# Semaphore waits on the Pool queue around the 32-partition residual subtraction of x, in a two-layer CIN kernel with split fp32r matmuls

A Trainium2 kernel in raw Bass, reviewed for correctness before it was run.

## The reference

~~~python
import numpy as np
import jax
import jax.numpy as jnp
def _softmax(x, axis=-1):
    return jax.nn.softmax(x, axis=axis)
def _gelu(x):
    return jax.nn.gelu(x, approximate=True)
def _silu(x):
    return jax.nn.silu(x)
def _sigmoid(x):
    return jax.nn.sigmoid(x)
def _layernorm(x, axis=-1, eps=1e-5):
    m = jnp.mean(x, axis=axis, keepdims=True)
    v = jnp.var(x, axis=axis, keepdims=True)
    return (x - m) / jnp.sqrt(v + eps)
def _scatter_add(tgt, idx, src, axis=0):
    return tgt.at[idx].add(src)
def _segment_sum(src, seg, n):
    return jax.ops.segment_sum(src, seg, n)
kernel_name = 'mk_rec_standalone_d1_rec_cafcfc'
def setup_inputs(seed: int = 0):
    np.random.seed(seed)
    _w = jnp.asarray
    def _rec_inputs():
        import jax
        import jax.numpy as jnp
        _rk = jax.random.key(seed)
        r_cin_inputs = 7.22013e-05 + 1.00017 * jax.random.normal(jax.random.fold_in(_rk, 1), (1024, 32, 64), jnp.float32)
        return r_cin_inputs
    r_cin_inputs = _rec_inputs()
    def _L0_rec_setup():
        import jax, jax.numpy as jnp
        import numpy as np
        FIELD = 32
        DIM = 64
        LAYER_SIZE = (128, 128)
        def _cin(x, weights, biases):
            B, F, D = x.shape
            hidden = x
            finals = []
            n_layers = len(weights)
            for i, (w, b) in enumerate(zip(weights, biases)):
                size = w.shape[0]
                z = jnp.einsum('bhd,bfd->bhfd', hidden, x).reshape(B, hidden.shape[1] * F, D)
                y = jnp.einsum('bcd,oc->bod', z, w) + b[None, :, None]
                y = jax.nn.relu(y)
                if i != n_layers - 1:
                    hidden, direct = (y[:, :size // 2, :], y[:, size // 2:, :])
                else:
                    direct = y
                finals.append(direct)
            return jnp.concatenate(finals, axis=1).sum(-1)
        key = jax.random.key(seed)
        ks = jax.random.split(key, 5)
        B = 4096
        x = jax.random.normal(ks[0], (B, FIELD, DIM), dtype=jnp.float32)
        field_nums = [FIELD]
        params = {}
        for i, size in enumerate(LAYER_SIZE):
            in_ch = field_nums[-1] * field_nums[0]
            fan = 1.0 / np.sqrt(in_ch)
            params[f'w{i}'] = jax.random.uniform(ks[1 + 2 * i % 4], (size, in_ch), minval=-fan, maxval=fan, dtype=jnp.float32)
            params[f'b{i}'] = jax.random.uniform(ks[2 + 2 * i % 4], (size,), minval=-fan, maxval=fan, dtype=jnp.float32)
            field_nums.append(size // 2)
        return {'cin_inputs': x, 'w0': params['w0'], 'b0': params['b0'], 'w1': params['w1'], 'b1': params['b1']}
    _L0_rec_all = _L0_rec_setup()
    _L0_rec_in = {k: v for k, v in _L0_rec_all.items() if k in ('w0', 'b0', 'w1', 'b1', )}
    del _L0_rec_all
    return {
        "r_cin_inputs": r_cin_inputs,
        "L0_rec_w0": _L0_rec_in["w0"],
        "L0_rec_b0": _L0_rec_in["b0"],
        "L0_rec_w1": _L0_rec_in["w1"],
        "L0_rec_b1": _L0_rec_in["b1"],
    }
def reference(r_cin_inputs, L0_rec_w0, L0_rec_b0, L0_rec_w1, L0_rec_b1):
    import jax
    import jax.numpy as jnp
    def _L0_rec_ref(cin_inputs, w0, b0, w1, b1):
        import jax, jax.numpy as jnp
        import numpy as np
        FIELD = 32
        DIM = 64
        LAYER_SIZE = (128, 128)
        def _cin(x, weights, biases):
            B, F, D = x.shape
            hidden = x
            finals = []
            n_layers = len(weights)
            for i, (w, b) in enumerate(zip(weights, biases)):
                size = w.shape[0]
                z = jnp.einsum('bhd,bfd->bhfd', hidden, x).reshape(B, hidden.shape[1] * F, D)
                y = jnp.einsum('bcd,oc->bod', z, w) + b[None, :, None]
                y = jax.nn.relu(y)
                if i != n_layers - 1:
                    hidden, direct = (y[:, :size // 2, :], y[:, size // 2:, :])
                else:
                    direct = y
                finals.append(direct)
            return jnp.concatenate(finals, axis=1).sum(-1)
        return _cin(cin_inputs, [w0, w1], [b0, b1])
    y = _L0_rec_ref(r_cin_inputs, L0_rec_w0, L0_rec_b0, L0_rec_w1, L0_rec_b1)
    return y
_drawn_inputs = setup_inputs
def setup_inputs(seed=0):
    import zlib
    import numpy as np
    out = dict(_drawn_inputs(seed))
    spreads = {}
    factors = {}
    for name, (base, spread) in spreads.items():
        noise = np.random.default_rng([zlib.crc32(name.encode()), seed]).standard_normal(out[name].shape)
        drawn = base * np.exp(spread * noise) if base else spread * noise
        out[name] = jnp.asarray(drawn.astype(out[name].dtype))
    for name, factor in factors.items():
        out[name] = (out[name] * factor).astype(out[name].dtype)
    return out
~~~

## The kernel before

This version failed with a data race:

~~~text
RaceCondition: Serialization hazard (Pool instruction with Q7 core 0 reading SBUF partitions 32-47 then Pool instruction with Q7 core 2 reading SBUF partitions 32-47): the earlier instruction is Pool instruction #6 and engine Pool is only synchronized with Pool instructions through #4 when the current instruction issues; two Q7 cores both reading, or both writing, the same 16 SBUF partitions at the same time can corrupt data and hang the Pool engine (seen on trn2 hardware). Make the Pool engine wait for the earlier instruction's completion before it issues the current one.
Earlier instruction:
I-2011 :  PL TensorTensor wait:S[s_xh]>=1 out=[dt.float32r@x_parts_set+65536:[[2048, 32], [1, 1024]]] in=[dt.float32@x_row_set+32768:[[1024, 32], [1, 1024]], dt.float32@x_parts_set+65536:[[2048, 32], [1, 1024]]] op=AluOpType.subtract  update:S[s_xl]++1
Current instruction:
I-2013 :  PL TensorTensor wait:S[s_sq]>=2 out=[dt.float32r@sql_set:[[256, 128], [1, 256]]] in=[dt.float32@sq_set:[[256, 128], [1, 256]], dt.float32@sqh_set:[[256, 128], [1, 256]]] op=AluOpType.subtract  update:S[s_sql]++1
~~~

~~~python
from contextlib import ExitStack
import concourse.bass as bass
from concourse import mybir
ALU = mybir.AluOpType
ACT = mybir.ActivationFunctionType
F32 = mybir.dt.float32
F32R = mybir.dt.float32r
AX_X = mybir.AxisListType.X
P = 128
QUAD = 32
BATCH, FIELD, DIM = 1024, 32, 64
SIZE = 128
HID = SIZE // 2
COLS = BATCH * DIM
BANK = 512
C = 2 * BANK
NCHUNK = COLS // C
BPC = C // DIM
CQ = C // 4
T1 = 4
T2 = HID * FIELD // P
LOADED = 8
NCAST = T2 - LOADED
RING2, RING1 = 4, 2
CAST = [t for t in range(T2) if not 1 <= t <= LOADED]
TILE2 = [m // 2 + 1 if m % 2 == 0 else CAST[m // 2] for m in range(T2)]
POOL, DVE, NATIVE = "pool", "dve", "native"
KIND1 = [POOL, POOL, POOL, POOL]
KIND2 = [POOL, DVE, POOL, NATIVE, POOL, DVE, POOL, NATIVE,
         POOL, DVE, POOL, NATIVE, POOL, DVE, POOL, NATIVE]
L1_BEFORE = {0: 0, 2: 1, 4: 2, 6: 3}
STEPS = []
for _pos in range(T2):
    if _pos in L1_BEFORE:
        STEPS.append((1, L1_BEFORE[_pos]))
    STEPS.append((2, _pos))
RELU2_AFTER, XS_AFTER, SQ_AFTER, RELU1_AFTER = 1, 2, 3, 13
RED1_AFTER, RED2_AFTER = 2, 4
SQ_BEFORE_L1 = 3
SUB_LAG = 2
CAST_AHEAD = 4
def kind(step):
    return (KIND1 if step[0] == 1 else KIND2)[step[1]]
def split_before(step):
    kinds = KIND1 if step[0] == 1 else KIND2
    return sum(k != NATIVE for k in kinds[:step[1]])
def subs_before(step, who):
    kinds = KIND1 if step[0] == 1 else KIND2
    return sum(k == who for k in kinds[:step[1]])
NSPLIT1 = sum(k != NATIVE for k in KIND1)
NSPLIT2 = sum(k != NATIVE for k in KIND2)
def wait(eng, sem, value):
    if isinstance(value, int) and value <= 0:
        return
    eng.wait_ge(sem, value)
def build(nc, x2, w1a, w1b, wsq, w2, sel, bias, out_direct, out_top):
    with ExitStack() as ctx:
        def sb(name, shape, dt=F32):
            return ctx.enter_context(nc.sbuf_tensor(name, shape, dt))
        def ps(name, shape):
            return ctx.enter_context(nc.psum_tensor(name, shape, F32))
        def sem(name):
            return ctx.enter_context(nc.semaphore(name))
        x_row = sb("x_row", [P, C])
        x_rot = sb("x_rot", [P, 2, LOADED, C])
        x_pack = sb("x_pack", [P, CQ])
        x_parts = sb("x_parts", [2 * QUAD, 2, C], F32R)
        z1, z1h, z1l = sb("z1", [P, RING1, C]), sb("z1h", [P, RING1, C], F32R), sb("z1l", [P, RING1, C], F32R)
        z2, z2h, z2l = sb("z2", [P, RING2, C]), sb("z2h", [P, RING2, C], F32R), sb("z2l", [P, RING2, C], F32R)
        sq, sqh, sql = sb("sq", [P, CQ]), sb("sqh", [P, CQ], F32R), sb("sql", [P, CQ], F32R)
        hidden = sb("hidden", [P, 2, C])
        direct = sb("direct", [P, C // 2])
        top = sb("top", [P, C])
        sum_direct = sb("sum_direct", [P, BATCH // 2])
        sum_top = sb("sum_top", [P, BATCH])
        w1h, w1l = sb("w1h", [P, T1, SIZE], F32R), sb("w1l", [P, T1, SIZE], F32R)
        w2h, w2l = sb("w2h", [P, T2, SIZE], F32R), sb("w2l", [P, T2, SIZE], F32R)
        wqh, wql = sb("wqh", [P, SIZE], F32R), sb("wql", [P, SIZE], F32R)
        natives = [p for p in range(T2) if KIND2[p] == NATIVE]
        w2n = sb("w2n", [P, max(1, len(natives)), SIZE])
        select = sb("select", [2 * QUAD, NCAST, P], F32R)
        biases = sb("biases", [P, 2])
        raw_w2 = x_rot[:, 1, 0:2, :].rearrange("p a (t o) -> p (a t) o", o=SIZE)
        raw_w1a = x_rot[:, 1, 2, 0:T1 * SIZE].rearrange("p (t o) -> p t o", o=SIZE)
        raw_w1b = x_rot[:, 1, 3, 0:T1 * SIZE].rearrange("p (t o) -> p t o", o=SIZE)
        raw_wsq = x_rot[:, 1, 4, 0:SIZE]
        raw_sel = x_rot[0:2 * QUAD, 1, 5, :].rearrange("p (t o) -> p t o", o=P)
        folded_w1 = x_rot[:, 1, 6, 0:T1 * SIZE].rearrange("p (t o) -> p t o", o=SIZE)
        y1 = ps("y1", [P, C])
        y2 = ps("y2", [P, C])
        cast = ps("cast", [P, 2, C])
        s_weights = sem("s_weights")
        s_folded = sem("s_folded")
        s_whigh = sem("s_whigh")
        s_wready = sem("s_wready")
        s_row = sem("s_row")
        s_pack = sem("s_pack")
        s_rot = [[sem(f"s_rot{par}_{t}") for t in range(LOADED)] for par in range(2)]
        s_xh = sem("s_xh")
        s_xl = sem("s_xl")
        s_cast = sem("s_cast")
        s_prod = {1: sem("s_prod1"), 2: sem("s_prod2")}
        s_high = {1: sem("s_high1"), 2: sem("s_high2")}
        s_low = {(1, POOL): sem("s_low1p"), (2, POOL): sem("s_low2p"),
                 (1, DVE): sem("s_low1v"), (2, DVE): sem("s_low2v")}
        s_mm = {1: sem("s_mm1"), 2: sem("s_mm2")}
        s_sq = sem("s_sq")
        s_sql = sem("s_sql")
        s_sqmm = sem("s_sqmm")
        s_hidden = sem("s_hidden")
        s_direct = sem("s_direct")
        s_top = sem("s_top")
        s_red1 = sem("s_red1")
        s_red2 = sem("s_red2")
        s_out = sem("s_out")
        s_carry = sem("s_carry")
        z = {1: z1, 2: z2}
        zh = {1: z1h, 2: z2h}
        zl = {1: z1l, 2: z2l}
        ring = {1: RING1, 2: RING2}
        tiles = {1: T1, 2: T2}
        nsplit = {1: NSPLIT1, 2: NSPLIT2}
        NWHIGH = 5
        NWLOW = 3
        def chunk_of(c, layer):
            return c + 1 if layer == 1 else c
        def steps_of(l1, l2):
            return [s for s in STEPS if (l1 if s[0] == 1 else l2)]
        def each_round(eng, one_round):
            one_round(-1, 0, True, False)
            one_round(0, 0, True, True)
            one_round(1, 1, True, True)
            with eng.Fori(1, NCHUNK // 2 - 1) as pair:
                one_round(2 * pair, 0, True, True)
                one_round(2 * pair + 1, 1, True, True)
            one_round(NCHUNK - 2, 0, True, True)
            one_round(NCHUNK - 1, 1, False, True)
        def rot_source(t, col):
            rows = x2[t:t + 1, bass.ds(col, C)]
            return bass.AP(rows.tensor, rows.offset, [[8 * COLS, 4], [COLS, QUAD], [1, C]])
        def row_source(col):
            rows = x2[0:1, bass.ds(col, C)]
            return bass.AP(rows.tensor, rows.offset, [[4 * COLS, 4], [COLS, QUAD], [1, C]])
        def pack_source(col):
            rows = x2[0:1, bass.ds(col, C)]
            return bass.AP(rows.tensor, rows.offset, [[CQ, 4], [COLS, QUAD], [1, CQ]])
        block = ctx.enter_context(nc.Block())
        @block.sync
        def _(sp):
            def load_row(c):
                sp.dma_start(x_row[:, :], row_source(c * C)).then_inc(s_row, 16)
                sp.dma_start(x_pack[:, :], pack_source(c * C)).then_inc(s_pack, 16)
            def load_rot(c, par, t):
                sp.dma_start(x_rot[:, par, t - 1, :], rot_source(t, c * C)).then_inc(s_rot[par][t - 1], 16)
            load_row(0)
            for t in range(1, T1 + 1):
                load_rot(0, 0, t)
            sp.dma_start(biases[:, :], bias).then_inc(s_weights, 16)
            sp.dma_start(raw_w1a, w1a).then_inc(s_weights, 16)
            sp.dma_start(raw_w1b, w1b).then_inc(s_weights, 16)
            sp.dma_start(raw_wsq, wsq).then_inc(s_weights, 16)
            sp.dma_start(raw_sel, sel).then_inc(s_weights, 16)
            sp.dma_start(raw_w2, w2).then_inc(s_weights, 16)
            for t in range(T1 + 1, LOADED + 1):
                load_rot(0, 0, t)
            sp.wait_ge(s_wready, NWLOW)
            sp.wait_ge(s_whigh, NWHIGH)
            for t in range(1, LOADED + 1):
                load_rot(1, 1, t)
            def before_dma(sem, value):
                sp.wait_ge(sem, value)
                sp.sem_inc(s_carry, 1)
            def one_round(c, par, l1, l2):
                for layer, k in steps_of(l1, l2):
                    if layer == 2 and k % 2 == 0:
                        before_dma(s_prod[2], T2 * c + k + 1)
                        load_rot(c + 2, par, TILE2[k])
                    if layer == 1 and k == T1 - 1:
                        before_dma(s_prod[1], T1 * (c + 2))
                        before_dma(s_xl, c + 2)
                        before_dma(s_sq, 2 * (c + 2))
                        load_row(c + 2)
            one_round(-1, 1, True, False)
            one_round(0, 0, True, True)
            one_round(1, 1, True, True)
            with sp.Fori(1, NCHUNK // 2 - 1) as pair:
                one_round(2 * pair, 0, True, True)
                one_round(2 * pair + 1, 1, True, True)
            sp.wait_ge(s_red1, NCHUNK)
            sp.dma_start(out_direct, sum_direct[:, :]).then_inc(s_out, 16)
            sp.wait_ge(s_red2, NCHUNK)
            sp.dma_start(out_top, sum_top[:, :]).then_inc(s_out, 16)
            sp.wait_ge(s_out, 32)
        @block.tensor
        def _(pe):
            pe.wait_ge(s_whigh, NWHIGH)
            pe.wait_ge(s_wready, NWLOW)
            def spread(c, par, m):
                if m == 0:
                    wait(pe, s_xl, c + 1)
                wait(pe, s_prod[2], T2 * c + 2 * m - 2)
                for h in range(2):
                    mm = pe.matmul(cast[:, m % 2, h * BANK:(h + 1) * BANK], select[:, m, :],
                                   x_parts[:, par, h * BANK:(h + 1) * BANK], start=True, stop=True)
                mm.then_inc(s_cast, 1)
            def products(c, layer, k):
                step, y = (layer, k), (y1 if layer == 1 else y2)
                n = chunk_of(c, layer)
                slot = k % ring[layer]
                first, last = k == 0, k == tiles[layer] - 1
                if first and layer == 1:
                    wait(pe, s_hidden, 2 * n)
                    wait(pe, s_direct, 2 * n)
                if first and layer == 2:
                    wait(pe, s_top, n)
                if kind(step) == NATIVE:
                    pe.wait_ge(s_prod[layer], tiles[layer] * n + k + 1)
                    for h in range(2):
                        mm = pe.matmul(y[:, h * BANK:(h + 1) * BANK], w2n[:, natives.index(k), :],
                                       z[layer][:, slot, h * BANK:(h + 1) * BANK],
                                       start=first, stop=last, skip_group_check=True)
                    mm.then_inc(s_mm[layer], 1)
                    return
                wh, wl = (w1h, w1l) if layer == 1 else (w2h, w2l)
                pe.wait_ge(s_high[layer], nsplit[layer] * n + split_before(step) + 1)
                for w, part in ((wl, zh), (wh, zh), (wh, zl)):
                    if part is zl:
                        who = kind(step)
                        kinds = KIND1 if layer == 1 else KIND2
                        pe.wait_ge(s_low[layer, who], kinds.count(who) * n + subs_before(step, who) + 1)
                    for h in range(2):
                        mm = pe.matmul(y[:, h * BANK:(h + 1) * BANK], w[:, k, :],
                                       part[layer][:, slot, h * BANK:(h + 1) * BANK],
                                       start=first and w is wl, stop=last and part is zl,
                                       skip_group_check=True)
                mm.then_inc(s_mm[layer], 1)
            def squares(n):
                pe.wait_ge(s_sql, n + 1)
                for w, part in ((wql, sqh), (wqh, sqh), (wqh, sql)):
                    for g in range(4):
                        rows = slice(g * QUAD, (g + 1) * QUAD)
                        mm = pe.matmul(y1[:, g * CQ:(g + 1) * CQ], w[rows, :], part[rows, :],
                                       start=False, stop=False, skip_group_check=True,
                                       tile_position=(g * QUAD, 0))
                mm.then_inc(s_sqmm, 1)
            def one_round(c, par, l1, l2):
                for layer, k in steps_of(l1, l2):
                    if layer == 2:
                        m, odd = divmod(k + CAST_AHEAD, 2)
                        if odd and m < NCAST:
                            spread(c, par, m)
                        elif odd and l1:
                            spread(c + 1, 1 - par, m - NCAST)
                    if layer == 1 and k == SQ_BEFORE_L1:
                        squares(c + 1)
                    products(c, layer, k)
            one_round(-1, 1, True, False)
            for m in range(CAST_AHEAD // 2):
                spread(0, 0, m)
            one_round(0, 0, True, True)
            one_round(1, 1, True, True)
            with pe.Fori(1, NCHUNK // 2 - 1) as pair:
                one_round(2 * pair, 0, True, True)
                one_round(2 * pair + 1, 1, True, True)
            one_round(NCHUNK - 2, 0, True, True)
            one_round(NCHUNK - 1, 1, False, True)
        @block.scalar
        def _(act):
            act.wait_ge(s_weights, 96)
            act.activation(w2h[:, :, :], raw_w2, ACT.Copy).then_inc(s_whigh, 1)
            act.activation(wqh[:, :], raw_wsq, ACT.Copy).then_inc(s_whigh, 1)
            act.activation(select[:, :, :], raw_sel, ACT.Copy).then_inc(s_whigh, 1)
            for n, p in enumerate(natives):
                last = act.activation(w2n[:, n, :], raw_w2[:, p, :], ACT.Copy)
            last.then_inc(s_whigh, 1)
            act.wait_ge(s_folded, 2)
            act.activation(w1h[:, :, :], folded_w1, ACT.Copy).then_inc(s_whigh, 1)
            def relu_top(n):
                act.wait_ge(s_mm[2], T2 * (n + 1))
                wait(act, s_red2, n)
                act.activation(top[:, :], y2[:, :], ACT.Relu, bias=biases[:, 1:2]).then_inc(s_top, 1)
            def relu_layer1(n, par):
                act.wait_ge(s_mm[1], T1 * (n + 1))
                wait(act, s_prod[2], T2 * (n - 1))
                for half in range(2):
                    act.activation(hidden[half * HID:(half + 1) * HID, par, :], y1[0:HID, :],
                                   ACT.Relu, bias=biases[0:HID, 0:1]).then_inc(s_hidden, 1)
                wait(act, s_red1, n)
                for half in range(2):
                    act.activation(direct[half * HID:(half + 1) * HID, :],
                                   y1[HID:P, half * BANK:(half + 1) * BANK],
                                   ACT.Relu, bias=biases[HID:P, 0:1]).then_inc(s_direct, 1)
            def split_x(n, par):
                act.wait_ge(s_row, 16 * (n + 1))
                wait(act, s_cast, NCAST * (n - 1))
                act.activation(x_parts[:, par, :], x_row[0:2 * QUAD, :], ACT.Copy).then_inc(s_xh, 1)
            def square(n):
                act.wait_ge(s_pack, 16 * (n + 1))
                wait(act, s_sqmm, n)
                act.activation(sq[:, :], x_pack[:, :], ACT.Square).then_inc(s_sq, 1)
                act.activation(sqh[:, :], x_pack[:, :], ACT.Square).then_inc(s_sq, 1)
            def one_round(c, par, l1, l2):
                for layer, k in steps_of(l1, l2):
                    at = STEPS.index((layer, k))
                    if kind((layer, k)) != NATIVE:
                        n, slot = chunk_of(c, layer), k % ring[layer]
                        act.wait_ge(s_prod[layer], tiles[layer] * n + k + 1)
                        act.activation(zh[layer][:, slot, :], z[layer][:, slot, :], ACT.Copy)\
                           .then_inc(s_high[layer], 1)
                    if at == RELU2_AFTER and l2 and not (isinstance(c, int) and c == 0):
                        relu_top(c - 1)
                    if l2 and l1 and at == XS_AFTER:
                        split_x(c + 1, 1 - par)
                    if l2 and l1 and at == SQ_AFTER:
                        square(c + 1)
                    if l2 and l1 and at == RELU1_AFTER:
                        relu_layer1(c + 1, 1 - par)
            split_x(0, 0)
            square(0)
            one_round(-1, 1, True, False)
            relu_layer1(0, 0)
            one_round(0, 0, True, True)
            one_round(1, 1, True, True)
            with act.Fori(1, NCHUNK // 2 - 1) as pair:
                one_round(2 * pair, 0, True, True)
                one_round(2 * pair + 1, 1, True, True)
            one_round(NCHUNK - 2, 0, True, True)
            one_round(NCHUNK - 1, 1, False, True)
            relu_top(NCHUNK - 1)
        @block.gpsimd
        def _(pool):
            def low_x(n, par):
                rows = slice(QUAD, 2 * QUAD)
                pool.wait_ge(s_xh, n + 1)
                pool.tensor_tensor(x_parts[rows, par, :], x_row[rows, :],
                                   x_parts[rows, par, :].bitcast(F32), ALU.subtract).then_inc(s_xl, 1)
            def low_square(n):
                pool.wait_ge(s_sq, 2 * (n + 1))
                pool.tensor_tensor(sql[:, :], sq[:, :], sqh[:, :].bitcast(F32),
                                   ALU.subtract).then_inc(s_sql, 1)
            def one_round(c, par, l1, l2):
                for layer, k in steps_of(l1, l2):
                    at = STEPS.index((layer, k))
                    if kind((layer, k)) == POOL:
                        n, slot = chunk_of(c, layer), k % ring[layer]
                        pool.wait_ge(s_high[layer], nsplit[layer] * n + split_before((layer, k)) + 1)
                        pool.tensor_tensor(zl[layer][:, slot, :], z[layer][:, slot, :],
                                           zh[layer][:, slot, :].bitcast(F32), ALU.subtract)\
                            .then_inc(s_low[layer, POOL], 1)
                    if l1 and l2 and at == XS_AFTER:
                        low_x(c + 1, 1 - par)
                    if l1 and l2 and at == SQ_AFTER:
                        low_square(c + 1)
            low_x(0, 0)
            low_square(0)
            each_round(pool, one_round)
        @block.vector
        def _(dve):
            dve.wait_ge(s_weights, 96)
            dve.tensor_tensor(folded_w1[:, 0:3, :], raw_w1a[:, 0:3, :], raw_w1b[:, 0:3, :],
                              ALU.add).then_inc(s_folded, 1)
            dve.tensor_tensor(folded_w1[:, 3, :], raw_w1a[:, 3, :], raw_w1b[:, 3, :],
                              ALU.add).then_inc(s_folded, 1)
            dve.wait_ge(s_whigh, NWHIGH)
            dve.tensor_tensor(w2l[:, :, :], raw_w2, w2h[:, :, :].bitcast(F32),
                              ALU.subtract).then_inc(s_wready, 1)
            dve.tensor_tensor(wql[:, :], raw_wsq, wqh[:, :].bitcast(F32),
                              ALU.subtract).then_inc(s_wready, 1)
            dve.wait_ge(s_folded, 2)
            dve.tensor_tensor(w1l[:, :, :], folded_w1, w1h[:, :, :].bitcast(F32),
                              ALU.subtract).then_inc(s_wready, 1)
            def product(c, par, layer, k):
                n, slot = chunk_of(c, layer), k % ring[layer]
                wait(dve, s_mm[layer], tiles[layer] * n + k + 1 - ring[layer])
                if layer == 1:
                    lp = 1 - par
                    if k == 0:
                        wait(dve, s_row, 16 * (n + 1))
                    dve.wait_ge(s_rot[lp][k], loads(n, lp))
                    dve.tensor_tensor(z1[:, slot, :], x_row[:, :], x_rot[:, lp, k, :],
                                      ALU.mult).then_inc(s_prod[1], 1)
                    return
                if k == 0:
                    dve.wait_ge(s_hidden, 2 * (n + 1))
                if k % 2:
                    dve.wait_ge(s_cast, NCAST * n + k // 2 + 1)
                    x = cast[:, (k // 2) % 2, :]
                else:
                    dve.wait_ge(s_rot[par][TILE2[k] - 1], loads(n, par))
                    x = x_rot[:, par, TILE2[k] - 1, :]
                dve.tensor_tensor(z2[:, slot, :], hidden[:, par, :], x, ALU.mult).then_inc(s_prod[2], 1)
            def loads(n, par):
                if isinstance(n, int):
                    return 16 * (n // 2 + 1)
                return 8 * (n - par) + 16
            def low(c, layer, k):
                n, slot = chunk_of(c, layer), k % ring[layer]
                dve.wait_ge(s_high[layer], nsplit[layer] * n + split_before((layer, k)) + 1)
                dve.tensor_tensor(zl[layer][:, slot, :], z[layer][:, slot, :],
                                  zh[layer][:, slot, :].bitcast(F32), ALU.subtract)\
                   .then_inc(s_low[layer, DVE], 1)
            def reduce_direct(n):
                dve.wait_ge(s_direct, 2 * (n + 1))
                dve.tensor_reduce(sum_direct[:, bass.ds(n * (BPC // 2), BPC // 2)],
                                  direct[:, :].rearrange("p (b d) -> p b d", d=DIM), AX_X, ALU.add)\
                   .then_inc(s_red1, 1)
            def reduce_top(n):
                dve.wait_ge(s_top, n + 1)
                dve.tensor_reduce(sum_top[:, bass.ds(n * BPC, BPC)],
                                  top[:, :].rearrange("p (b d) -> p b d", d=DIM), AX_X, ALU.add)\
                   .then_inc(s_red2, 1)
            def one_round(c, par, l1, l2):
                due = []
                for layer, k in steps_of(l1, l2):
                    at = STEPS.index((layer, k))
                    product(c, par, layer, k)
                    if kind((layer, k)) == DVE:
                        due.append((at + SUB_LAG, layer, k))
                    while due and due[0][0] <= at:
                        low(c, *due.pop(0)[1:])
                    if l2 and at == RED1_AFTER:
                        reduce_direct(c)
                    if l2 and at == RED2_AFTER and not (isinstance(c, int) and c == 0):
                        reduce_top(c - 1)
                for _, layer, k in due:
                    low(c, layer, k)
            one_round(-1, 1, True, False)
            one_round(0, 0, True, True)
            one_round(1, 1, True, True)
            with dve.Fori(1, NCHUNK // 2 - 1) as pair:
                one_round(2 * pair, 0, True, True)
                one_round(2 * pair + 1, 1, True, True)
            one_round(NCHUNK - 2, 0, True, True)
            one_round(NCHUNK - 1, 1, False, True)
            reduce_top(NCHUNK - 1)
def kernel(r_cin_inputs, L0_rec_w0, L0_rec_b0, L0_rec_w1, L0_rec_b1):
    import numpy as np
    import concourse.bacc as bacc
    from concourse.bass_utils import run_bass_kernel_spmd
    x = np.asarray(r_cin_inputs)
    rows = np.ascontiguousarray(x.transpose(1, 0, 2)).reshape(FIELD, COLS)
    x2 = np.concatenate([rows, rows], axis=0)
    p = np.arange(P)
    q, i = p // QUAD, p % QUAD
    w0 = np.asarray(L0_rec_w0).reshape(SIZE, FIELD, FIELD)
    t1 = np.arange(1, T1 + 1)
    row_field = np.broadcast_to((i + 4 * q) % FIELD, (T1, P))
    rot_field = (i[None] + t1[:, None] + 8 * q[None]) % FIELD
    w1a = w0[:, row_field, rot_field].transpose(2, 1, 0)
    w1b = w0[:, rot_field, row_field].transpose(2, 1, 0).copy()
    w1b[3 * QUAD:, T1 - 1, :] = 0
    wsq = w0[:, i, i].T
    w1 = np.asarray(L0_rec_w1).reshape(SIZE, HID, FIELD)
    t2 = np.array(TILE2)
    w2 = w1[:, np.broadcast_to(p % HID, (T2, P)), (i[None] + t2[:, None] + 8 * q[None]) % FIELD]
    w2 = w2.transpose(2, 1, 0)
    sel = np.zeros((2 * QUAD, NCAST, P), np.float32)
    for m, t in enumerate(CAST):
        f = (i + t + 8 * q) % FIELD
        sel[f, m, p] = 1
        sel[QUAD + (f - 4) % FIELD, m, p] = 1
    bias = np.stack([np.asarray(L0_rec_b0), np.asarray(L0_rec_b1)], axis=1)
    arrays = {"x2": x2, "w1a": w1a, "w1b": w1b, "wsq": wsq, "w2": w2, "sel": sel, "bias": bias}
    arrays = {k: np.ascontiguousarray(v) for k, v in arrays.items()}
    nc = bacc.Bacc("TRN2", target_bir_lowering=False, num_devices=1)
    args = [nc.dram_tensor(k, v.shape, mybir.dt.from_np(v.dtype), kind="ExternalInput").ap()
            for k, v in arrays.items()]
    out_direct = nc.dram_tensor("out_direct", (P, BATCH // 2), F32, kind="ExternalOutput").ap()
    out_top = nc.dram_tensor("out_top", (P, BATCH), F32, kind="ExternalOutput").ap()
    build(nc, *args, out_direct, out_top)
    got = run_bass_kernel_spmd(nc, [arrays], core_ids=[0]).results[0]
    direct = np.asarray(got["out_direct"]).reshape(2, HID, NCHUNK, BPC // 2).transpose(2, 0, 3, 1)
    direct = direct.reshape(BATCH, HID)
    return np.ascontiguousarray(np.concatenate([direct, np.asarray(got["out_top"]).T], axis=1))
~~~

## The change

The kernel computes both CIN layers chunk by chunk. fp32 operands are split into a high and a low fp32r part, and Pool computes many of the low parts. One Pool subtraction, `low_x`, works on partitions 32–63 only, so its Q7 cores serve other partitions than in the 128-partition Pool instructions. The change makes Pool wait for its previous subtraction before `low_x`, and for `low_x` itself before anything that follows, so that the two partition layouts never overlap in time.

~~~diff
--- before.py
+++ after.py
@@ -333,8 +333,9 @@
                 rows = slice(QUAD, 2 * QUAD)
                 pool.wait_ge(s_xh, n + 1)
                 pool.tensor_tensor(x_parts[rows, par, :], x_row[rows, :],
                                    x_parts[rows, par, :].bitcast(F32), ALU.subtract).then_inc(s_xl, 1)
+                pool.wait_ge(s_xl, n + 1)
             def low_square(n):
                 pool.wait_ge(s_sq, 2 * (n + 1))
                 pool.tensor_tensor(sql[:, :], sq[:, :], sqh[:, :].bitcast(F32),
                                    ALU.subtract).then_inc(s_sql, 1)
@@ -347,8 +348,12 @@
                         pool.tensor_tensor(zl[layer][:, slot, :], z[layer][:, slot, :],
                                            zh[layer][:, slot, :].bitcast(F32), ALU.subtract)\
                             .then_inc(s_low[layer, POOL], 1)
                     if l1 and l2 and at == XS_AFTER:
+                        wl, wk = [s for s in STEPS[:at + 1] if kind(s) == POOL][-1]
+                        kinds = KIND1 if wl == 1 else KIND2
+                        pool.wait_ge(s_low[wl, POOL],
+                                     kinds.count(POOL) * chunk_of(c, wl) + subs_before((wl, wk), POOL) + 1)
                         low_x(c + 1, 1 - par)
                     if l1 and l2 and at == SQ_AFTER:
                         low_square(c + 1)
             low_x(0, 0)
~~~

## The check

The check is the build for the chip, then a run in the instruction-level simulator with its race detector on. The run must end, and the outputs must be finite and agree with the reference within bounds. The ways it can end:

A. it passes
B. a data race: two accesses to the same memory (SBUF, PSUM or DRAM) that nothing orders, a PSUM bank conflict among them
C. a semaphore race: a wait that different increments can meet, or an increment or clear that is not ordered with a wait and can change what the wait sees
D. deadlock or hang: instructions wait on each other for ever, whether the build finds the cycle, the simulator stops, or the run times out
E. NaN or inf turns up in an output or on the way
F. wrong values: finite, but they differ from the reference by more than the check allows
G. a read of memory that was never written or still holds another tile's data, or an access out of bounds
H. the build refuses the kernel: no space, an operand or instruction that the hardware rules do not allow, or a check of the builder such as low-precision accumulation
I. the chip stops the program with an error

## The review, before the run

**The reported hazard.** The report pairs `low_x(0, 0)` (core 0 on partitions 32–47) with `low_square(0)` (core 2 on them). `pool.wait_ge(s_xl, n + 1)` now stands between the two. Only Pool increments `s_xl`, once per chunk, so value n+1 is exactly `low_x(n)`.

**Before `low_x` inside a round.**
- `XS_AFTER` is 2, and `STEPS[:3]` is (1,0), (2,0), (2,1). Step (2,1) is of DVE kind, so Pool's last instruction there is (2,0).
- The new wait is `s_low[2, POOL] >= 8*c + 0 + 1`. `KIND2` holds eight POOL entries, so (2,0) of chunk c raises the count to exactly 8c+1.
- The older (1,0) subtraction precedes it on the same in-order cores.

**After `low_x` inside a round.** The next Pool instruction is (1,1), then `low_square`. Both come behind the `s_xl` wait. Every other Pool instruction spans 128 partitions, so core k always serves its own sixteen.

**Trips.** Rounds 0 to 62 call `low_x(c + 1)`. Round −1 has `l2` false and round 63 has `l1` false, so neither does. The register form `8 * c + 1` has the same shape as PE's waits.

**Deadlock.** Both new waits are on work Pool has already issued.
- `low_x(c+1)` needs `split_x(c+1)`, which needs row c+1 (loaded in round c−1) and `s_cast >= 8c` (reached in round c−1).
- DVE (1,3) needs PE (1,1), which needs the Pool subtraction after `low_x`; ACT has issued its part by step 3.
- DVE product (2,5) needs `s_mm[2] >= 16c+2`, which needs `low(2,1)`, issued at step 4.
- PE's `spread(c, 2)` needs only DVE product (2,1). No cycle found.

**Buffers checked and found safe.**
- `x_row`, `x_pack`: reloaded only after `s_prod[1] >= 4(c+2)`, `s_xl >= c+2` and `s_sq >= 2(c+2)`, which cover every reader.
- `x_rot`: each slot has its own semaphore and is reloaded after the layer-2 product that last reads it. The raw weights in parity 1 are released by `s_wready` 3 and `s_whigh` 5.
- `x_parts`: two parities; `split_x(n)` waits `s_cast >= 8(n-1)`, so chunk n−2 has been read. PE waits on `s_xl`, which covers ACT's rows too.
- `z`, `zh`, `zl`: reuse is guarded by `s_mm` less the ring size (2 or 4). PE had waited for the high and low parts, so that wait covers ACT, Pool and DVE.
- `cast`: `s_prod[2] >= 16c+2m-2` is product 2m−3, the reader of cast m−2. The slots lie in different banks.
- `y1`, `y2`, `sq*`, `hidden`, `direct`, `top`: each rewrite waits for its reader (`s_hidden`/`s_direct`, `s_top`, `s_sqmm`, `s_prod[2]`, `s_red1`, `s_red2`).

**Semaphores.** Pool and DVE have separate `s_low` semaphores. `s_weights` and `s_out` are waited at full count.

**Values.**
- Layer 1 covers field differences 1–16 with difference 16 folded once; `squares` adds the diagonal after the `start` matmuls.
- `x_row[32+j]` is field j+4, matching `sel[QUAD + (f - 4) % FIELD]`.
- Layer 2 uses offsets 0–15, and its two halves differ by 16.
- High and low parts keep near-fp32 precision. The change touches no value.

**Build.** The earlier version already reached the simulator. Two waits add no memory and no semaphore.

**Least trusted place.** In `squares`, matmuls at `tile_position=(g * QUAD, 0)` for g = 0 and 1 write different columns of the same bank with no wait between them, as do g = 2 and 3. The Trainium skill's PSUM page says different row tiles must not write one bank × quadrant at once. The earlier run stopped before reaching this code, so that run does not show whether the check objects. The change does not touch it.

Chances: A 0.80, B 0.09, C 0.02, D 0.02, E 0.01, F 0.03, G 0.01, H 0.01, I 0.01

Forecast: A

## The result

The version failed with a data race.

~~~text
PsumBankConflict: PSUM bank conflict (core 0): PE WRITE(y1) and the earlier PE WRITE(y1) both use PSUM bank 0, partitions 0-31, and nothing orders them: the earlier instruction is PE instruction #19 and engine PE is only synchronized with PE instructions through #6. PSUM collision: two Tensor Engine matmuls from different row tiles (stationary operands at SBUF partitions 0 and 32, tiling mode 32x128) write the same PSUM bank quadrant (partitions 0-127 and 0-127) without ordering. The PE array runs different row tiles of one tiling mode concurrently; on trn2 this is NRT error 1004 (PSUM_COLLISION) at 4 or more fp32 columns per matmul and silently wrong sums at 1-2 columns. Order the two with a semaphore wait, or put them on different banks. (neuron-cc's scheduler fences such pairs, in a pass concourse does not run; Tile serializes the accesses to each PSUM bank.)
Prior Instruction I-379 :  PE Matmult wait:S[s_sql]>=1 out=[dt.float32@y1_set:[[1024, 128], [1, 256]]] in=[dt.float32r@sqh_set:[[256, 32], [1, 256]], dt.float32r@wql_set:[[128, 32], [1, 128]]] start_tensor_calc=False stop_tensor_calc=False tile_size=(32, 128) tile_position=(0, 0) 
Current Instruction I-380 :  PE Matmult out=[dt.float32@y1_set+256:[[1024, 128], [1, 256]]] in=[dt.float32r@sqh_set+8192:[[256, 32], [1, 256]], dt.float32r@wql_set+4096:[[128, 32], [1, 128]]] start_tensor_calc=False stop_tensor_calc=False tile_size=(32, 128) tile_position=(32, 0) 
  F
~~~

## The repair

A later version passed the same check. Against the failing version:

~~~diff
--- before.py
+++ after.py
@@ -64,7 +64,7 @@
         x_row = sb("x_row", [P, C])
         x_rot = sb("x_rot", [P, 2, LOADED, C])
         x_pack = sb("x_pack", [P, CQ])
-        x_parts = sb("x_parts", [2 * QUAD, 2, C], F32R)
+        x_parts = sb("x_parts", [P, 2, C], F32R)
         z1, z1h, z1l = sb("z1", [P, RING1, C]), sb("z1h", [P, RING1, C], F32R), sb("z1l", [P, RING1, C], F32R)
         z2, z2h, z2l = sb("z2", [P, RING2, C]), sb("z2h", [P, RING2, C], F32R), sb("z2l", [P, RING2, C], F32R)
         sq, sqh, sql = sb("sq", [P, CQ]), sb("sqh", [P, CQ], F32R), sb("sql", [P, CQ], F32R)
@@ -75,16 +75,16 @@
         sum_top = sb("sum_top", [P, BATCH])
         w1h, w1l = sb("w1h", [P, T1, SIZE], F32R), sb("w1l", [P, T1, SIZE], F32R)
         w2h, w2l = sb("w2h", [P, T2, SIZE], F32R), sb("w2l", [P, T2, SIZE], F32R)
-        wqh, wql = sb("wqh", [P, SIZE], F32R), sb("wql", [P, SIZE], F32R)
+        wqh, wql = sb("wqh", [P, 4, SIZE], F32R), sb("wql", [P, 4, SIZE], F32R)
         natives = [p for p in range(T2) if KIND2[p] == NATIVE]
         w2n = sb("w2n", [P, max(1, len(natives)), SIZE])
-        select = sb("select", [2 * QUAD, NCAST, P], F32R)
+        select = sb("select", [P, NCAST, P], F32R)
         biases = sb("biases", [P, 2])
         raw_w2 = x_rot[:, 1, 0:2, :].rearrange("p a (t o) -> p (a t) o", o=SIZE)
         raw_w1a = x_rot[:, 1, 2, 0:T1 * SIZE].rearrange("p (t o) -> p t o", o=SIZE)
         raw_w1b = x_rot[:, 1, 3, 0:T1 * SIZE].rearrange("p (t o) -> p t o", o=SIZE)
-        raw_wsq = x_rot[:, 1, 4, 0:SIZE]
-        raw_sel = x_rot[0:2 * QUAD, 1, 5, :].rearrange("p (t o) -> p t o", o=P)
+        raw_wsq = x_rot[:, 1, 4, 0:4 * SIZE].rearrange("p (g o) -> p g o", o=SIZE)
+        raw_sel = x_rot[:, 1, 5, :].rearrange("p (t o) -> p t o", o=P)
         folded_w1 = x_rot[:, 1, 6, 0:T1 * SIZE].rearrange("p (t o) -> p t o", o=SIZE)
         y1 = ps("y1", [P, C])
         y2 = ps("y2", [P, C])
@@ -238,10 +238,8 @@
                 pe.wait_ge(s_sql, n + 1)
                 for w, part in ((wql, sqh), (wqh, sqh), (wqh, sql)):
                     for g in range(4):
-                        rows = slice(g * QUAD, (g + 1) * QUAD)
-                        mm = pe.matmul(y1[:, g * CQ:(g + 1) * CQ], w[rows, :], part[rows, :],
-                                       start=False, stop=False, skip_group_check=True,
-                                       tile_position=(g * QUAD, 0))
+                        mm = pe.matmul(y1[:, g * CQ:(g + 1) * CQ], w[:, g, :], part[:, :],
+                                       start=False, stop=False, skip_group_check=True)
                 mm.then_inc(s_sqmm, 1)
             def one_round(c, par, l1, l2):
                 for layer, k in steps_of(l1, l2):
@@ -268,7 +266,7 @@
         def _(act):
             act.wait_ge(s_weights, 96)
             act.activation(w2h[:, :, :], raw_w2, ACT.Copy).then_inc(s_whigh, 1)
-            act.activation(wqh[:, :], raw_wsq, ACT.Copy).then_inc(s_whigh, 1)
+            act.activation(wqh[:, :, :], raw_wsq, ACT.Copy).then_inc(s_whigh, 1)
             act.activation(select[:, :, :], raw_sel, ACT.Copy).then_inc(s_whigh, 1)
             for n, p in enumerate(natives):
                 last = act.activation(w2n[:, n, :], raw_w2[:, p, :], ACT.Copy)
@@ -293,7 +291,7 @@
             def split_x(n, par):
                 act.wait_ge(s_row, 16 * (n + 1))
                 wait(act, s_cast, NCAST * (n - 1))
-                act.activation(x_parts[:, par, :], x_row[0:2 * QUAD, :], ACT.Copy).then_inc(s_xh, 1)
+                act.activation(x_parts[:, par, :], x_row[:, :], ACT.Copy).then_inc(s_xh, 1)
             def square(n):
                 act.wait_ge(s_pack, 16 * (n + 1))
                 wait(act, s_sqmm, n)
@@ -369,7 +367,7 @@
             dve.wait_ge(s_whigh, NWHIGH)
             dve.tensor_tensor(w2l[:, :, :], raw_w2, w2h[:, :, :].bitcast(F32),
                               ALU.subtract).then_inc(s_wready, 1)
-            dve.tensor_tensor(wql[:, :], raw_wsq, wqh[:, :].bitcast(F32),
+            dve.tensor_tensor(wql[:, :, :], raw_wsq, wqh[:, :, :].bitcast(F32),
                               ALU.subtract).then_inc(s_wready, 1)
             dve.wait_ge(s_folded, 2)
             dve.tensor_tensor(w1l[:, :, :], folded_w1, w1h[:, :, :].bitcast(F32),
@@ -454,12 +452,13 @@
     w1a = w0[:, row_field, rot_field].transpose(2, 1, 0)
     w1b = w0[:, rot_field, row_field].transpose(2, 1, 0).copy()
     w1b[3 * QUAD:, T1 - 1, :] = 0
-    wsq = w0[:, i, i].T
+    wsq = np.zeros((P, 4, SIZE), np.float32)
+    wsq[p, q] = w0[:, i, i].T
     w1 = np.asarray(L0_rec_w1).reshape(SIZE, HID, FIELD)
     t2 = np.array(TILE2)
     w2 = w1[:, np.broadcast_to(p % HID, (T2, P)), (i[None] + t2[:, None] + 8 * q[None]) % FIELD]
     w2 = w2.transpose(2, 1, 0)
-    sel = np.zeros((2 * QUAD, NCAST, P), np.float32)
+    sel = np.zeros((P, NCAST, P), np.float32)
     for m, t in enumerate(CAST):
         f = (i + t + 8 * q) % FIELD
         sel[f, m, p] = 1
~~~

## Which parts matter

Each of these was run through the same check:

- the repair without its part at lines 372 to 372 (from `dve.tensor_tensor(wql[:, :], raw_wsq, wqh[:, :].bitcast(F32),`) of the failing version: passed the check
- only the part of the repair at lines 67 to 67 (from `x_parts = sb("x_parts", [2 * QUAD, 2, C], F32R)`) of the failing version: was refused by the build ("AssertionError: matmul contraction dimension (K) mismatch: lhsT has 64, rhs has 128 /   line 475, in kernel: build(nc, *args, out_direct, out_top) /   line 194, in build: @block.tensor")
- only the part of the repair at lines 78 to 87 (from `wqh, wql = sb("wqh", [P, SIZE], F32R), sb("wql", [P, SIZE], F32R)`) of the failing version: was refused by the build ("AssertionError: in_.size() = 16384, out.size() = 65536 in_.shape = (128, 128), out.shape = (128, 4, 128) /   line 475, in kernel: build(nc, *args, out_direct, out_top) /   line 148, in build: @block.sync")
- only the part of the repair at lines 241 to 244 (from `rows = slice(g * QUAD, (g + 1) * QUAD)`) of the failing version: was refused by the build ("IndexError: too many indices for AP: access pattern is 2-dimensional, but 3 were indexed /   line 194, in build: @block.tensor /   line 255, in _: one_round(-1, 1, True, False)")
- only the part of the repair at lines 271 to 296 (from `act.activation(wqh[:, :], raw_wsq, ACT.Copy).then_inc(s_whigh, 1)`) of the failing version: was refused by the build ("IndexError: too many indices for AP: access pattern is 2-dimensional, but 3 were indexed /   line 475, in kernel: build(nc, *args, out_direct, out_top) /   line 267, in build: @block.scalar")
- only the part of the repair at lines 372 to 372 (from `dve.tensor_tensor(wql[:, :], raw_wsq, wqh[:, :].bitcast(F32),`) of the failing version: was refused by the build ("IndexError: too many indices for AP: access pattern is 2-dimensional, but 3 were indexed /   line 475, in kernel: build(nc, *args, out_direct, out_top) /   line 362, in build: @block.vector")

## Why

**The fault.** It lies in `squares`, which the change did not touch. For each of the pairs `((wql, sqh), (wqh, sqh), (wqh, sql))` it issues four matmuls. Each reads `w[rows, :]` and `part[rows, :]` with `rows = slice(g * QUAD, (g + 1) * QUAD)`. Each writes `y1[:, g * CQ:(g + 1) * CQ]` at `tile_position=(g * QUAD, 0)`.

`CQ` is 256 and `BANK` is 512. So g = 0 and g = 1 both write y1's first bank, and g = 2 and g = 3 both write its second. All four write partitions 0–127. The row tiles differ (0, 32, 64, 96), so the PE array may run these matmuls at the same time. The only wait is `pe.wait_ge(s_sql, n + 1)` before the first matmul.

**How the message arises.**
- Round −1 has layer 1 only. Steps (1,0), (1,1) and (1,2) issue six matmuls each, 18 in all.
- `squares(0)` then runs before step (1,3). Its first matmul being PE instruction #19 fits that count.
- I-379 reads `sqh` and `wql` at their starts, which is g = 0 of the first pair. I-380 reads `sqh_set+8192` (32 × 256) and `wql_set+4096` (32 × 128) and writes `y1_set+256`, which is g = 1.
- "Only synchronized through #6" also fits. PE's latest knowledge comes from `s_high` for step (1,2). The DVE product behind it waited for `s_mm[1] >= 1`, the end of the first six matmuls.

**Why it appeared only now.** The previous run stopped at the instruction that increments `s_sql`, the `low_square` with `wait:S[s_sq]>=2`. PE could not enter `squares(0)` without that increment. With the new Pool waits the run went further and met a fault that was already there. The Pool report did not come back, and the repaired version keeps those waits and passes.

**What repairs it.**
- `mm = pe.matmul(y1[:, g * CQ:(g + 1) * CQ], w[:, g, :], part[:, :], ...)` contracts over all 128 partitions and drops `tile_position`. The four matmuls no longer occupy different row tiles.
- The sums stay the same because the host builds `wsq = np.zeros((P, 4, SIZE), np.float32)` and `wsq[p, q] = w0[:, i, i].T`. Partition p has weights only in slot g = p // 32 and zeros elsewhere.
- `wqh`, `wql`, `raw_wsq` and the ACT copy to `wqh` take the extra dimension that this needs.

This is a cure: it removes the concurrency, not just the report.

**What the part runs decide.** The repair without the line 372 part passed. `wql[:, :]` on the three-dimensional tensor names the same data as `wql[:, :, :]`, so that line is spelling. Every part run alone was refused by the build for a shape or index mismatch. Those refusals show only that the parts depend on each other.

**What is not settled.** The repair also widens `x_parts`, `select`, `raw_sel`, `sel` and `split_x` from 64 to 128 partitions. That touches `spread`, whose matmuls write `cast` and always start at partition 0, so they form a single row tile. They are not in the reported pair, and by the rule in the message they need no change. The repair without this widening was not run. Nor was the repaired `squares` without the Pool waits. The g = 2 and g = 3 pair was never reported, because the run stopped at the first pair.

## On a chip

Yes, it should do harm. The Trainium skill's PSUM page records, from measurement, that writes from different row tiles of one tiling mode into one bank × quadrant raise error 1004 at four or more fp32 columns per matmul, and these write 256; the tool message says the same. This kernel itself was not shown on a chip.

## The review in hindsight

The review named the cause but chose another letter. Its "Least trusted place" describes the reported pair: "matmuls at `tile_position=(g * QUAD, 0)` for g = 0 and 1 write different columns of the same bank with no wait between them". It also cited the rule that forbids this, then gave A 0.80 and B 0.09.

The sentences "so that run does not show whether the check objects" and "The change does not touch it" are both true. What went wrong is the weight put on them: an unreached place was treated as probably harmless. But the check judges the whole kernel, and its race case includes PSUM bank conflicts.

The code settled the matter before any run. `CQ` is half of `BANK`, the row tiles are 0 and 32, each matmul writes 256 columns, and the loop over g holds no wait. Every condition of the cited rule was met.

The line that "each rewrite waits for its reader" for `y1` covers reads against writes only. It does not close PE writes against PE writes.

The Pool analysis held: the earlier hazard did not return, and the repaired version, which keeps the Pool waits, ran to its end without deadlock.

## What to carry to other kernels

When a run stopped early, a fix to its first report can expose code that the run did not reach, so review that code as if it were new. For matmuls that use only some of the rows, list the row tile, the tiling mode and the PSUM bank of each pair that no wait separates; different row tiles of one tiling mode that write one bank and quadrant must be ordered or kept apart, for example by a wait on the earlier matmul's completion or an explicit drain, by separate banks, or by a full 128-row contraction with zeros in the unused weights and finite data in the rows that meet them. PE program order alone does not order such a pair.
